# A change to a kernel

A Trainium2 kernel in raw Bass. Each change is traced through the code before it is run; then its result is given, and at the end why.

## The kernel

This version passes the check below. Parts that the changes do not touch are left out, as marked.

~~~python
from contextlib import ExitStack
import concourse.bass as bass
from concourse import mybir
P = 128
N = 1250
T = -(-N // P)
NP = T * P
LAST = N - (T - 1) * P
E = 41250
ET = -(-E // P)
D = 768
KD = D // P
H, HID = 4, 256
HC = H * HID
KH = HC // P
HS = HID + 2
XS = D + 2
WSCALE = 64.0
LN_EPS = 1e-5
# ... lines 20 to 33 stand in the diff
KS = 2 * NP
PAD_DST = 2000
RANGE_BIG = 1024.0
F16_EXACT = 2048
C1 = 5
W1C = C1 * P
PSLOTS = 5
# ... lines 41 to 52 left out
KB = 1024
def gnn_program(nc, x, src, dst, W0, b0, W1, a_src1, a_dst1, b1, g1, be1, Wr1, br1,
                W2, a_src2, a_dst2, b2, g2, be2, Wr2, br2, out):
    dt = mybir.dt
    f32, f16, bf16, i32, i16, u16 = dt.float32, dt.float16, dt.bfloat16, dt.int32, dt.int16, dt.uint16
    ALU, AX, ACT = mybir.AluOpType, mybir.AxisListType, mybir.ActivationFunctionType
    ds = bass.ds
    bytes_of = {f32: 4, i32: 4, f16: 2, bf16: 2, i16: 2, u16: 2}
    with ExitStack() as ctx:
        def sem(name):
            return ctx.enter_context(nc.semaphore(name))
        ARENA = 207 * KB
        arena = ctx.enter_context(nc.sbuf_tensor("arena", [P, ARENA // 4], f32))
        psum = ctx.enter_context(nc.psum_tensor("psum", [P, 8 * 512], f32))
        def at(byte, shape, dtype, parts=P):
            n = 1
            for s in shape:
                n *= s
            size = n * bytes_of[dtype]
            assert byte % 4 == 0 and byte + size <= ARENA, (byte, shape)
            v = arena[0:parts, byte // 4:byte // 4 + -(-size // 4)]
            if dtype != f32:
                v = v.bitcast(dtype)
            v = v[:, 0:n]
            if len(shape) == 2:
                v = v.rearrange("p (a b) -> p a b", a=shape[0])
            elif len(shape) == 3:
                v = v.rearrange("p (a b c) -> p a b c", a=shape[0], b=shape[1])
            return v
        pos = 0
        def small(shape, dtype, parts=P):
            nonlocal pos
            v = at(pos, shape, dtype, parts)
            n = 1
            for s in shape:
                n *= s
            pos += -(-n * bytes_of[dtype] // 4) * 4
            return v
        ident = small([P], f32)
        ident_w = small([P + P - WD], f16)
        ident_h = ident_w[:, P - WD:]
        ones_h = small([2], f16)
        half = small([T], f32)
        flag_i = small([1], i32)
        over = small([1], f32)
        ones_f = small([1], f32)
        deg = small([T], f32)
        deg_hi = small([T], f32)
        dinv = small([T], f32)
        stats = small([2, 6], f32)
        mv = small([2], f32)
        veps = small([1], f32)
        rstd = small([1], f32)
        stats2 = small([C2, 2 * 6], f32)
        mv2 = small([C2, 2], f32)
        veps2 = small([C2], f32)
        rstd2 = small([C2], f32)
        late_pos = pos
        asd_w = small([8, T], f32)
        asd = small([8, T], f32)
        as_s = small([4, T], f32)
        mx = small([4, T], f32)
        zz = small([4, T], f32)
        mm = small([4, T], f32)
# ... lines 117 to 123 stand in the diff
        endm1 = small([1], f32, NB)
        tmm = small([2, EG], f32)
        rows_sb = small([P], f32, 80)
        assert pos <= 4 * KB, pos
        par_rows = at(4 * KB, [4, HC], f32)
        CT = at(20 * KB, [T, NP], u16)
        assert T * NP * 2 == 25 * KB
# ... lines 131 to 141 stand in the diff
        w0_lo = at(195 * KB, [KD, D], f16)
        src_i = at(156 * KB, [EG, P], i32)
        dst_i = at(156 * KB + 1536, [EG, P], i32)
        hi_i = at(159 * KB, [EG, P], i32)
        lo_i = at(159 * KB + 1536, [EG, P], i32)
        dst_f = at(162 * KB, [EG, P], f32)
        key_f = at(162 * KB + 1536, [EG, P], f32)
        lo_f = at(165 * KB, [EG, P], f32)
        t_io = at(20 * KB, [EG * P], f32, NB)
        r_a = at(22 * KB, [EG * P], f32, NB)
# ... lines 152 to 162 stand in the diff
        hs_hi = at(95 * KB, [T, D], f16)
        hs_lo = at(110 * KB, [T, D], f16)
        x_sb = at(126 * KB, [T, D], f32)
        h_sb = at(156 * KB, [T, D], f32)
        y0 = at(186 * KB, [2, D], f32)
        x1_sb = x_sb
        neg = at(70 * KB, [T, NP], bf16)
        x1t_hi = at(95 * KB, [KD, NP], f16)
        x1t_lo = at(110 * KB, [KD, NP], f16)
        w1_hi = at(156 * KB, [KD, HC], f16)
        w1_lo = at(168 * KB, [KD, HC], f16)
# ... lines 174 to 177 left out
        wr1_hi = at(126 * KB, [KD, HC], f16)
        wr1_lo = at(138 * KB, [KD, HC], f16)
# ... lines 180 to 188 left out
        h1t_hi = [at((b + 2 * j) * KB, [KH, P], f16) for b in (146, 95) for j in range(C1)]
        h1t_lo = [at((b + 2 * j) * KB, [KH, P], f16) for b in (156, 105) for j in range(C1)]
        uv_row = [[at(b * KB + 2560 * i, [W1C], f32) for i in range(2)] for b in (180, 166)]
        w2 = [at((45 + 3 * k if k < KH - 1 else 186) * KB, [2, D], f16) for k in range(KH)]
        wst2 = [at(172 * KB, [D], f32), at(175 * KB, [D], f32)]
        wr2_hi = [at(126 * KB + 1536 * k, [D], f16) for k in range(KH)]
        wr2_lo = [at(81 * KB + 256 + 1536 * k, [D], f16) for k in range(KH)]
        wstr2 = [at(115 * KB, [D], f32), at(118 * KB, [D], f32)]
        xl2_hi = at(66 * KB, [T, XS], f16)
        xl2_lo = at(189 * KB, [T, XS], f16)
# ... lines 199 to 211 left out
        pp_hi = [at(166 * KB + KB * i, [W2C], f16) for i in range(P2SLOTS)]
        pp_lo = [at(166 * KB + KB * i + 512, [W2C], f16) for i in range(P2SLOTS)]
        y2 = [at(95 * KB + 3 * KB * i, [D], f32) for i in range(2)]
        y3 = [at(101 * KB + 3 * KB * i, [D], f32) for i in range(2)]
        r2_ld = [at(107 * KB, [D], f32), at(110 * KB, [D], f32)]
        asd2 = asd[:, 0:2, :].rearrange("p a t -> p (a t)")
        uv2 = uv[:, 0:2, :].rearrange("p a t -> p (a t)")
# ... lines 219 to 225 stand in the diff
        p_tr = [psum[:, 3072:3072 + D], psum[:, 0:D]]
        p_rows = bank(1, P, 80)
        p_x = [psum[:, 1024 + 1024 * i:2048 + 1024 * i] for i in range(2)]
        p_att = psum[:, 0:512 * C1].rearrange("p (j n) -> p j n", j=C1)
        p_h = psum[:, 512 * 6:512 * 8]
        p_att2 = [psum[:, 2048 * i:2048 * i + 2048].rearrange("p (j n) -> p j n", j=C2) for i in range(2)]
# ... lines 232 to 236 left out
        uv_d = nc.dram_tensor("uv_scratch", [8 * NP], f32).ap()
        as2_d = nc.dram_tensor("as2_scratch", [2 * NP], f32).ap()
        uv2_d = nc.dram_tensor("uv2_scratch", [2 * NP], f32).ap()
        def everywhere(row):
# ... lines 241 to 247 stand in the diff
            x1_tr x1t_hi_ok x1t_lo_ok as_ok as_tr as_rows as_dram asr0 asr1 max_ok
            xl_done xl_read xl_ones r1_done r1_read r1_sb r1_out0 r1_out1 neg_out
            uv_free uv_ok uv_tr uv_rows uv_dram uvr0 uvr1 ex_ok g_ok pf_ok p_free rsum_ok att_read
            ln_var ln_rstd h1_ok h1_tr h1t_hi_ok h1t_lo_ok r_in0 r_in1
# ... lines 252 to 259 left out
        def step_count():
            here, before = 0, 0
            def steps_done(new=0):
                nonlocal here
                here += new
                return here + before
# ... lines 266 to 270 left out
            def leave_loop(outside, rounds, steps):
                nonlocal here, before
                assert here - outside[0] == steps, (here - outside[0], steps)
# ... lines 274 to 276 left out
        W_ROWS = [(W0, KD), (W1, KD), (Wr1, KD), (W2, KH), (Wr2, KH)]
        W_FIRST = [sum(k for _, k in W_ROWS[:i]) for i in range(5)]
        W_STAGE = [wst0, wst1, wstr1, wst2, wstr2]
        W_PARTS = [[[hi[:, k, :] for k in range(kn)], [lo[:, k, :] for k in range(kn)]]
                   for hi, lo, kn in ((w0_hi, w0_lo, KD), (w1_hi, w1_lo, KD), (wr1_hi, wr1_lo, KD))] + [
                       [[w2[k][:, m, :] for k in range(KH)] for m in range(2)], [wr2_hi, wr2_lo]]
        @block.sync
        def _(sp):
# ... lines 285 to 291 left out
            def weights(i, ks=None):
                for k in ks if ks is not None else range(W_ROWS[i][1]):
                    q = W_FIRST[i] + k
                    slots = len(W_STAGE[i])
                    before = q - (slots if k >= slots else 6)
                    if before >= 0:
                        sp.wait_ge(S["w_hi"], before + 1)
                        sp.wait_ge(S["w_lo"], before + 1)
                    sp.dma_start(W_STAGE[i][k % slots], W_ROWS[i][0][k * P:(k + 1) * P, :]).then_inc(S[f"w_in{q % 6}"], 16)
            for t in range(T):
                if t == 2:
                    weights(0)
# ... lines 304 to 308 left out
            sp.wait_ge(S["h_done"], T)
            weights(1)
# ... lines 311 to 317 left out
            weights(2)
# ... lines 319 to 343 left out
            weights(3, [0, 1])
# ... lines 345 to 349 left out
            weights(3, [2, 3])
            rows(1, 3)
            weights(3, [4])
            residual(4)
            residual(5)
            weights(3, [5, 6, 7])
# ... lines 356 to 358 left out
            weights(4)
# ... lines 360 to 386 left out
            sp.dma_start(out[(T - 1) * P:N, :], y3[(T - 1) % 2][0:LAST]).then_inc(S["out_dma"], 16)
            sp.wait_ge(S["out_dma"], 16 * (T + 1))
        @block.gpsimd
        def _(pool):
# ... lines 391 to 397 stand in the diff
                pool.iota(thr[:, c:c + 1], [[0, 1]], base=c * WD, channel_multiplier=WD,
                          allow_small_or_imprecise_dtypes=True).then_inc(S["iotas"], 1)
            pool.iota(t_io, [[1, EG * P]], base=0, **loose).then_inc(S["iotas"], 1)
            pool.memset(ident, 0.0).then_inc(S["ident_ok"], 1)
            pool.memset(ident_w, 0.0).then_inc(S["ident_ok"], 1)
            pool.wait_ge(S["ident_ok"], 2)
            for m, shift in ((ident, 0), (ident_w, P - WD)):
                pool.affine_select(out=m, in_=m, compare_op=ALU.not_equal, fill=1.0, base=shift,
                                   pattern=[[-1, P + shift]], channel_multiplier=1).then_inc(S["ident_ok"], 1)
            pool.memset(x_sb[:, T - 1, :], 0.0).then_inc(S["pads"], 1)
            pool.memset(zero_h, 0.0).then_inc(S["iotas"], 1)
# ... lines 409 to 411 left out
            def param(name, row, slot, n=HC):
                pool.dma_start(par_rows[:, slot, 0:n], everywhere(row)).then_inc(S[name], 16)
            flat = "h c -> (h c)"
            pool.wait_ge(S["blk_done"], NB)
# ... lines 416 to 430 left out
            pool.wait_ge(S["w_lo"], W_FIRST[2])
# ... lines 432 to 439 left out
            for t in range(T):
                pool.wait_ge(S["r1_read"], t + 3)
                pool.tensor_tensor(r_st[t % 2], r_st[t % 2], par_rows[:, 3, :], ALU.add).then_inc(S["r1_sb"], 1)
# ... lines 443 to 452 left out
            for t in range(T):
# ... lines 454 to 456 left out
                if t == C1 - 1:
                    pool.wait_ge(S["p_free"], 2 * H * T)
                    pool.wait_ge(S["w_lo"], W_FIRST[4])
# ... lines 460 to 473 left out
            for part, row in enumerate((u2_row, v2_row)):
                pool.dma_start(row, everywhere(uv2_d[part * NP:(part + 1) * NP])).then_inc(S["uvr2"], 16)
# ... lines 476 to 487 left out
        def _(pe):
            pe.wait_ge(S["ident_ok"], 4)
            pe.wait_ge(S["keys_prep"], 4)
            for g in range(EG):
                pe.transpose(p_key[:, g * P:(g + 1) * P], key_f[:, g, :], ident)
                last = pe.transpose(p_lo3[:, g * P:(g + 1) * P], lo_f[:, g, :], ident)
            last.then_inc(S["keys_tr"], 1)
            for g in range(EG):
                for m, o in enumerate((p_min, p_max)):
                    last = pe.matmul(o[:, g * P:(g + 1) * P], tmm[:, m, g:g + 1].to_broadcast([P, NB]), ident,
                                     start=True, stop=True)
            last.then_inc(S["tile_rows"], 1)
            def transposes(t):
                pe.wait_ge(S[f"x_in{t}"], 16)
                if t >= 2:
                    pe.wait_ge(S["h_read"], t - 1)
                else:
                    pe.wait_ge(S["ident_ok"], 4)
                for k in range(KD):
                    last = pe.transpose(p_out[t % 2][:, k * P:(k + 1) * P], x_sb[:, t, k * P:(k + 1) * P], ident)
                last.then_inc(S["x_tr"], 1)
# ... lines 509 to 511 left out
            for c in range(2):
                last = pe.matmul(p_rng[:, c * NB:(c + 1) * NB], span[:, c:c + 1], ident[0:NB, 0:NB], start=True, stop=True)
            last.then_inc(S["ranges_t"], 1)
            def product(o, lhs, rhs, t, kn, width, ks=None):
                for k in ks or range(kn):
                    for n, part in enumerate(lhs):
                        for m, w in enumerate(rhs[:2 - n]):
                            for a in range(0, width, 512):
                                b = min(a + 512, width)
# ... lines 521 to 551 stand in the diff
                    pe.wait_ge(S[made], t + 1 if n else (t + 1) * SUBS)
                    for k in range(T):
# ... lines 554 to 574 stand in the diff
            pe.matmul(p_flag, over, ones_f, start=True, stop=True).then_inc(S["flag_done"], 1)
            pe.wait_ge(S["flag_ok"], 1)
            big = pe.alloc_register("big_counts")
            pe.reg_load(big, flag_i[0:1, 0:1])
            pe.sem_inc(S["gcn_read"], 2)
            with pe.Fori(0, T // 2) as i:
                for par in range(2):
                    t = i * 2 + par
                    pe.wait_ge(S["gcn_read"], t + 1)
                    def aggregate(counts, k, low=False):
                        for n, part in enumerate((hs_hi, hs_lo)):
                            for a, b in ((0, 512), (512, D)):
                                ins = pe.matmul(p_out[par][:, a:b], counts, part[:, k, a:b],
# ... lines 588 to 590 left out
                    for k in range(T - 1):
                        pe.wait_ge(S["hs_lo_ok"], k + 1)
                        aggregate(c_hi[:, k, ds(t * P, P)], k)
# ... lines 594 to 597 left out
                    aggregate(c_hi[:, T - 1, ds(t * P, P)], T - 1).then_inc(S["gcn_done"], 1)
            def masks():
                pe.wait_ge(S["gcn_read"], T + 2)
                for t in range(T):
                    if t >= 2:
                        pe.wait_ge(S["neg_ok"], t - 1)
                    for k in range(T):
                        last = pe.transpose(p_neg[t % 2][:, k * P:(k + 1) * P], c_hi[:, k, t * P:(t + 1) * P], ident_h)
                    last.then_inc(S["neg_tr"], 1)
# ... lines 607 to 610 left out
            for what, t in X1_ORDER:
                if what == "tr":
                    pe.wait_ge(S["x1_ok"], t + 1)
                    pe.wait_ge(S["x1t_lo_ok"], t + 1)
                    for k in range(KD):
                        last = pe.transpose(p_tr[t % 2][:, k * P:(k + 1) * P], x1_sb[:, t, k * P:(k + 1) * P], ident)
                    last.then_inc(S["x1_tr"], 1)
                    if t == 1:
                        masks()
                else:
                    pe.wait_ge(S["w_lo"], W_FIRST[2])
                    pe.wait_ge(S["x1t_lo_ok"], t + 3)
                    pe.wait_ge(S["xl_read"], t + 1)
                    product(p_x[t % 2], (x1t_hi, x1t_lo), (w1_hi, w1_lo), t, KD, HC).then_inc(S["xl_done"], 1)
            pe.wait_ge(S["w_lo"], W_FIRST[3])
# ... lines 626 to 629 left out
            def r1_tile(t, par):
                pe.wait_ge(S["r1_read"], t + 1)
                product(p_x[par], (x1t_hi, x1t_lo), (wr1_hi, wr1_lo), t, KD, HC).then_inc(S["r1_done"], 1)
# ... lines 633 to 655 left out
            def h1_transposes(t):
# ... lines 657 to 659 left out
                for k in range(KH):
                    last = pe.transpose(p_h[:, k * P:(k + 1) * P], att[t][:, k * P:(k + 1) * P], ident)
                last.then_inc(S["h1_tr"], 1)
            def attend1(n):
                ch, k = n // T, n % T
                pe.wait_ge(S["pf_ok"], n + 1)
                for j in range(C1):
                    if k == 0 and ch:
                        pe.wait_ge(S["att_read"], (ch - 1) * C1 + j + 1)
                    last = pe.matmul(p_att[:, j, 0:HID + 1], pf[n % PSLOTS][:, j * P:(j + 1) * P],
                                     xl[ch % H][:, k, 0:HID + 1], start=(k == 0), stop=(k == T - 1))
                last.then_inc(S["p_free"], 1)
# ... lines 672 to 678 left out
            pe.wait_ge(S["w_lo"], W_FIRST[4])
# ... lines 680 to 683 left out
            pe.wait_ge(S["w_lo"], W_FIRST[4] + KH)
# ... lines 685 to 699 left out
            def attend(c, k, j):
                for m, (p, xl2, w) in enumerate(((pp_hi, xl2_hi, D + 1), (pp_hi, xl2_lo, D), (pp_lo, xl2_hi, D + 1))):
                    for a, b in ((0, 512), (512, w)):
                        ins = pe.matmul(psum[:, ds((c % 2) * 2048 + j * 1024 + a, b - a)],
# ... lines 704 to 706 left out
            with pe.Fori(0, T // C2 - 1) as c:
                pe.wait_ge(S["att2_read"], c + 1)
                for k in range(T):
                    pe.wait_ge(S["pl2_ok"], c * T + k + 1)
                    for j in range(C2):
                        last = attend(c, k, j)
                    last.then_inc(S["p2_free"], 1)
            c = T // C2 - 1
            pe.wait_ge(S["att2_read"], c + 1)
            for j in range(C2):
                for k in range(T):
                    pe.wait_ge(S["pl2_ok"], c * T + k + 1)
                    last = attend(c, k, j)
                last.then_inc(S["last_done"], 1)
        @block.scalar
        def _(act):
            awaited = act.alloc_register("awaited")
            def cast(out_, in_, signal, scale=1.0):
                act.activation(out_, in_, ACT.Copy, scale=scale).then_inc(signal, 1)
            def weights(i, ks=None):
                for k in ks if ks is not None else range(W_ROWS[i][1]):
                    q = W_FIRST[i] + k
                    act.wait_ge(S[f"w_in{q % 6}"], 16 * (q // 6 + 1))
                    cast(W_PARTS[i][0][k], W_STAGE[i][k % len(W_STAGE[i])], S["w_hi"], WSCALE)
            def xt_high(t):
                act.wait_ge(S["x_tr"], t + 1)
                cast(xt_hi[:, :, t * P:(t + 1) * P], p_out[t % 2].rearrange("p (k n) -> p k n", k=KD), S["xt_hi_ok"])
# ... lines 734 to 749 stand in the diff
                act.activation(hs_hi[:, t, :], h_sb[:, t, :], ACT.Copy, scale=dinv[:, t:t + 1]).then_inc(S["hs_hi_ok"], 1)
            act.wait_ge(S["hs_lo_ok"], T)
            weights(1)
            for what, t in X1_ORDER:
                if what == "tr":
                    act.wait_ge(S["x1_tr"], t + 1)
                    cast(x1t_hi[:, :, t * P:(t + 1) * P], p_tr[t % 2].rearrange("p (k n) -> p k n", k=KD), S["x1t_hi_ok"])
                else:
                    weights(2, WR1_AT.get(t, ()))
            act.sem_inc(S["uv_free"], 2)
            for t in range(T):
# ... lines 761 to 764 left out
                cast(r_st[t % 2], p_x[t % 2], S["r1_read"], 1 / WSCALE)
# ... lines 766 to 768 left out
            def xl2_high(t):
                act.wait_ge(S["xl2_done"], t + 1)
                cast(xl2_hi[:, t, 0:D], p_x[t % 2][:, 0:D], S["xl2_hi_ok"], 1 / WSCALE)
            def h1_high(t):
                act.wait_ge(S["h1_tr"], t + 1)
                cast(h1t_hi[t], p_h.rearrange("p (k n) -> p k n", k=KH), S["h1t_hi_ok"])
# ... lines 775 to 779 left out
            def exps(n):
# ... lines 781 to 787 left out
                for e, row, a in ((e1, uv_row[ch % 2][0], asd), (e2, uv_row[ch % 2][1], as_s)):
                    act.activation(e[s], row, ACT.Exp, bias=a[:, ch % H, k:k + 1]).then_inc(S["ex_ok"], 1)
            for n in range(H * T):
                exps(n)
            for n in range(H * T):
                if n in W2_AT:
                    k = W2_AT.index(n)
                    act.wait_ge(S["p_free"], (H + 1 + (k > 2) + (k == KH - 1)) * T)
                    weights(3, [k])
# ... lines 797 to 805 left out
            for t in range(C1, T):
                xl2_high(t)
                for k in range(2 * (t - C1), min(2 * (t - C1) + 2, KH)):
                    weights(4, [k])
# ... lines 810 to 812 left out
            with act.Fori(0, T // C2) as c:
                def high2(k):
# ... lines 815 to 820 left out
                    cast(pp_hi[k % P2SLOTS], ppf[k % ESLOTS], S["ph2_ok"])
                for k in range(T):
# ... lines 823 to 825 left out
                    for e, row, a in ((ee1, u2_row, asd), (ee2, v2_row, as_s)):
                        act.activation(e[k % ESLOTS], row[:, ds(c * W2C, W2C)], ACT.Exp, bias=a[:, 0, k:k + 1]).then_inc(S["ex2_ok"], 1)
# ... lines 828 to 831 left out
        def _(dve):
            steps_done, enter_loop, leave_loop = step_count()
            awaited = dve.alloc_register("awaited")
            def weights(i, ks=None):
                for k in ks if ks is not None else range(W_ROWS[i][1]):
                    q = W_FIRST[i] + k
                    dve.wait_ge(S[f"w_in{q % 6}"], 16 * (q // 6 + 1))
                    dve.wait_ge(S["w_hi"], q + 1)
                    dve.scalar_tensor_tensor(W_PARTS[i][1][k], W_STAGE[i][k % len(W_STAGE[i])], WSCALE, W_PARTS[i][0][k],
                                             ALU.mult, ALU.subtract).then_inc(S["w_lo"], 1)
# ... lines 842 to 846 left out
            dve.tensor_scalar(lo_i, src_i, P - 1, None, ALU.bitwise_and).then_inc(S["dve"], 1)
            dve.wait_ge(S["dve"], steps_done(1))
            dve.scalar_tensor_tensor(key_f, hi_i, float(KS), dst_f, ALU.mult, ALU.add).then_inc(S["keys_prep"], 1)
            dve.tensor_copy(lo_f, lo_i).then_inc(S["keys_prep"], 1)
            dve.tensor_reduce(tmm[:, 0, :], dst_f, axis=AX.X, op=ALU.min).then_inc(S["keys_prep"], 1)
# ... lines 852 to 861 stand in the diff
            dve.wait_ge(S["iotas"], IOTAS)
            dve.tensor_scalar(r_a, p_max, thr[:, 0:1], None, ALU.is_ge).then_inc(S["dve"], 1)
            dve.wait_ge(S["dve"], steps_done(1))
            dve.scalar_tensor_tensor(r_b, p_min, thr[:, 1:2], r_a, ALU.is_lt, ALU.mult).then_inc(S["dve"], 1)
            dve.wait_ge(S["dve"], steps_done(1))
            dve.scalar_tensor_tensor(r_c, r_b, -RANGE_BIG, t_io, ALU.mult, ALU.add).then_inc(S["dve"], 1)
            dve.wait_ge(S["dve"], steps_done(1))
            dve.scalar_tensor_tensor(r_d, t_io, 1.0, r_b, ALU.add, ALU.mult).then_inc(S["dve"], 1)
# ... lines 870 to 874 left out
            dve.tensor_scalar(span[:, 0:1], span[:, 0:1], RANGE_BIG, None, ALU.add).then_inc(S["dve"], 1)
# ... lines 876 to 878 left out
            dve.tensor_scalar(endm1, span[:, 1:2], -1.0, None, ALU.add).then_inc(S["dve"], 1)
# ... lines 880 to 884 left out
            first_t, end_t = range_t[:, 0:NB], range_t[:, NB:2 * NB]
            dve.tensor_tensor(groups, end_t, first_t, ALU.subtract).then_inc(S["dve"], 1)
            dve.wait_ge(S["dve"], steps_done(1))
            dve.tensor_scalar(groups, groups, float(G - 1), float(G_INVERSE), ALU.add, ALU.mult).then_inc(S["dve"], 1)
            dve.wait_ge(S["dve"], steps_done(1))
            dve.tensor_scalar(groups, groups, G_SHIFT, None, ALU.arith_shift_right).then_inc(S["dve"], 1)
            dve.wait_ge(S["dve"], steps_done(1))
            dve.tensor_scalar(g_tiles, groups, float(G), None, ALU.mult).then_inc(S["dve"], 1)
            dve.tensor_scalar(g_latest, groups, float(-G), float(ETP), ALU.mult, ALU.add).then_inc(S["dve"], 1)
            dve.wait_ge(S["dve"], steps_done(2))
            dve.tensor_copy(n_groups, groups).then_inc(S["dve"], 1)
            steps_done(1)
            dve.tensor_tensor(first_t, first_t, g_latest, ALU.min).then_inc(S["dve"], 1)
# ... lines 898 to 925 stand in the diff
                    def pairs(v, width):
# ... lines 927 to 953 stand in the diff
            dve.tensor_copy(deg_hi, p_deg[:, 0:T]).then_inc(S["dve"], 1)
            dve.wait_ge(S["dve"], steps_done(1))
            dve.tensor_tensor(deg, p_deg[:, T:2 * T], deg_hi, ALU.add).then_inc(S["dinv_ok"], 1)
            dve.wait_ge(S["dinv_ok"], 1)
            dve.tensor_scalar(zz[:, 0, :], deg, float(F16_EXACT), None, ALU.is_gt).then_inc(S["dve"], 1)
# ... lines 959 to 963 left out
            for t in range(T):
                dve.wait_ge(S["hs_hi_ok"], t + 1)
                dve.scalar_tensor_tensor(hs_lo[:, t, :], h_sb[:, t, :], dinv[:, t:t + 1], hs_hi[:, t, :],
                                         ALU.mult, ALU.subtract).then_inc(S["hs_lo_ok"], 1)
            def moments(y, width, signal):
# ... lines 969 to 974 left out
                dve.tensor_scalar(veps, mv[:, 1:2], LN_EPS, None, ALU.add).then_inc(signal, 1)
            dve.wait_ge(S["par_b0"], 16)
            for t in range(T):
                xt, y = x_sb[:, t, :], y0[:, t % 2, :]
                dve.wait_ge(S["gcn_done"], t + 1)
                dve.scalar_tensor_tensor(y, p_out[t % 2], dinv[:, t:t + 1], xt, ALU.mult, ALU.add).then_inc(S["gcn_read"], 1)
                dve.wait_ge(S["gcn_read"], t + 3)
                dve.tensor_tensor(y, y, par_rows[:, 2, 0:D], ALU.add).then_inc(S["dve"], 1)
# ... lines 983 to 985 left out
                dve.tensor_scalar(xt, y, mv[:, 0:1], rstd, ALU.subtract, ALU.mult).then_inc(S["x1_ok"], 1)
                dve.wait_ge(S["x1_ok"], t + 1)
                if 2 <= t < 2 + KD:
                    weights(1, [t - 2])
            def masks():
                for t in range(T):
                    dve.wait_ge(S["neg_tr"], t + 1)
                    dve.tensor_scalar(neg[:, t, :], p_neg[t % 2], 0.0, NEG_BIG, ALU.is_equal, ALU.mult).then_inc(S["neg_ok"], 1)
            def max_as(row, col, t, out_, mask):
                dve.wait_ge(S["dve"], steps_done() - 1)
                dve.tensor_tensor_reduce(out=out_, in0=mask, in1=row, scale=1.0, scalar=NEG_BIG,
                                         op0=ALU.add, op1=ALU.max, accum_out=mx[:, col, t:t + 1]).then_inc(S["dve"], 1)
                steps_done(1)
            def project(t, heads, width, psum_, junk_, rows=(0, 1)):
                if t:
                    dve.wait_ge(S["dve"], steps_done())
                for j in range(2 * heads):
                    a = slice(j % heads * width, (j % heads + 1) * width)
                    ins = dve.tensor_tensor_reduce(out=junk_[:, j, :], in0=psum_[:, a], in1=par_rows[:, rows[j // heads], a], scale=1.0,
                                                   scalar=0.0, op0=ALU.mult, op1=ALU.add, accum_out=asd_w[:, j, t:t + 1])
# ... lines 1006 to 1009 left out
            for what, t in X1_ORDER:
                if what == "tr":
                    dve.wait_ge(S["x1t_hi_ok"], t + 1)
                    dve.tensor_tensor(x1t_lo[:, :, t * P:(t + 1) * P], p_tr[t % 2].rearrange("p (k n) -> p k n", k=KD),
# ... lines 1014 to 1016 left out
                else:
# ... lines 1018 to 1021 left out
                    for i, pair in enumerate(xl_pairs):
                        cols = slice(2 * i * HID, 2 * (i + 1) * HID)
                        ins = dve.scalar_tensor_tensor(pair[:, :, t, 0:HID], p_x[t % 2][:, cols].rearrange("p (h n) -> p h n", h=2), 1 / WSCALE,
                                                       par_rows[:, 2, cols].rearrange("p (h n) -> p h n", h=2), ALU.mult, ALU.add)
                    ins.then_inc(S["xl_read"], 1)
                    weights(2, WR1_AT.get(t, ()))
            dve.wait_ge(S["dve"], steps_done())
            dve.tensor_scalar(asd, asd_w, 1 / WSCALE, None, ALU.mult).then_inc(S["as_ok"], 1)
            dve.wait_ge(S["as_ok"], 1)
            dve.tensor_scalar(as_s, asd[:, 0:H, :], SLOPE, None, ALU.mult).then_inc(S["dve"], 1)
# ... lines 1032 to 1046 left out
            def shifts(heads, signal):
                ad, z, m = asd[:, heads:2 * heads, :], zz[:, 0:heads, :], mm[:, 0:heads, :]
                dve.tensor_tensor(z, mx[:, 0:heads, :], ad, ALU.add).then_inc(S["dve"], 1)
                dve.wait_ge(S["dve"], steps_done(1))
                dve.scalar_tensor_tensor(m, z, SLOPE, z, ALU.mult, ALU.max).then_inc(S["dve"], 1)
# ... lines 1052 to 1054 left out
                dve.scalar_tensor_tensor(uv[:, heads:2 * heads, :], ad, SLOPE, m, ALU.mult, ALU.subtract).then_inc(signal, 1)
# ... lines 1056 to 1059 left out
            def xl2_low(t):
# ... lines 1061 to 1065 left out
                dve.scalar_tensor_tensor(xl2_lo[:, t, 0:D], p_x[t % 2][:, 0:D], 1 / WSCALE, xl2_hi[:, t, 0:D],
                                         ALU.mult, ALU.subtract).then_inc(S["xl2_lo_ok"], 1)
            def sums(ch):
                dve.wait_ge(S["p_free"], (ch + 1) * T)
                dve.tensor_scalar(ssum, p_att[:, :, HID:HID + 1].rearrange("p j n -> p (j n)"), SOFTMAX_EPS, None, ALU.add).then_inc(S["dve"], 1)
# ... lines 1071 to 1074 left out
            def make_weights(n):
# ... lines 1076 to 1083 left out
                dve.scalar_tensor_tensor(pf[n % PSLOTS], e1[s], 1.0, CT[:, k, ds(ch // H * W1C, W1C)],
                                         ALU.min, ALU.mult).then_inc(S["pf_ok"], 1)
# ... lines 1086 to 1088 left out
            def norm_start(t):
# ... lines 1090 to 1092 left out
                dve.scalar_tensor_tensor(y, y, mv[:, 0:1], par_rows[:, 1, :], ALU.subtract, ALU.mult).then_inc(S["dve"], 1)
                steps_done(1)
            def norm_end(t):
# ... lines 1096 to 1098 left out
                dve.scalar_tensor_tensor(y, y, rstd, par_rows[:, 0, :], ALU.mult, ALU.add).then_inc(S["dve"], 1)
                dve.wait_ge(S["dve"], steps_done(1))
                dve.wait_ge(S[f"r_in{t % 2}"], (t // 2 + 1) * 16)
                dve.scalar_tensor_tensor(y, y, 0.0, r_ld[t % 2], ALU.max, ALU.add).then_inc(S["h1_ok"], 1)
# ... lines 1103 to 1109 left out
            for n in range(H * T):
                if n - 1 in W2_AT:
                    weights(3, [W2_AT.index(n - 1)])
# ... lines 1113 to 1130 left out
            for t in range(C1, T):
                xl2_low(t)
                weights(4, range(2 * (t - C1), min(2 * (t - C1) + 2, KH)))
            dve.wait_ge(S["dve"], steps_done())
            dve.tensor_scalar(asd[:, 0:2, :], asd_w[:, 0:2, :], 1 / WSCALE, None, ALU.mult).then_inc(S["as2_ok"], 1)
            dve.wait_ge(S["as2_ok"], 1)
            dve.tensor_scalar(as_s[:, 0, :], asd[:, 0, :], SLOPE, None, ALU.mult).then_inc(S["dve"], 1)
# ... lines 1138 to 1142 left out
            dve.tensor_tensor(par_rows[:, 3, 0:D], par_rows[:, 3, 0:D], par_rows[:, 2, 0:D], ALU.add).then_inc(S["dve"], 1)
            dve.wait_ge(S["dve"], steps_done(1))
            for t in range(T):
                dve.wait_ge(S[f"xb_in{t % 2}"], 16 * (t // 2 + 1))
                dve.tensor_tensor(xb_ld[t % 2], xb_ld[t % 2], par_rows[:, 3, 0:D], ALU.add).then_inc(S["dve"], 1)
# ... lines 1148 to 1151 left out
                dve.scalar_tensor_tensor(r2_st[t % 2], p_x[t % 2][:, 0:D], 1 / WSCALE, xb_ld[t % 2],
                                         ALU.mult, ALU.add).then_inc(S["r2_sb"], 1)
# ... lines 1154 to 1167 left out
            def make_p(c, first=False):
# ... lines 1169 to 1171 left out
                for k in range(T):
# ... lines 1173 to 1180 left out
                    dve.scalar_tensor_tensor(ppf[s], ee1[s], 1.0, CT[:, k, ds(c * W2C, W2C)],
                                             ALU.min, ALU.mult).then_inc(S["pf2_ok"], 1)
                low2(T - 2)
                low2(T - 1)
            def moments2(js, n):
# ... lines 1186 to 1196 left out
                dve.tensor_scalar(veps2[:, js[0]:js[-1] + 1], mv2[:, js[0]:js[-1] + 1, 1:2].rearrange("p j a -> p (j a)"), LN_EPS, None,
                                  ALU.add).then_inc(S["ln2_var"], 1)
            def finish(c, js, n):
                first, end = js[0], js[-1] + 1
                acc = psum[:, ds((c % 2) * 2048, 2048)].rearrange("p (j n) -> p j n", j=C2)
                dve.tensor_scalar(ssum[:, first:end], acc[:, first:end, D:D + 1].rearrange("p j n -> p (j n)"), SOFTMAX_EPS, None, ALU.add).then_inc(S["dve"], 1)
# ... lines 1203 to 1205 left out
                for j in js:
                    ins = dve.scalar_tensor_tensor(y2[j], acc[:, j, 0:D], rsum[:, j:j + 1], par_rows[:, 0, 0:D], ALU.mult, ALU.add)
# ... lines 1208 to 1215 left out
                for j in js:
                    dve.wait_ge(S[f"r2_in{j}"], (c + 1) * 16)
                    dve.scalar_tensor_tensor(y2[j], y2[j], rstd2[:, j:j + 1], r2_ld[j], ALU.mult, ALU.add).then_inc(S["r2_used"], 1)
# ... lines 1219 to 1222 left out
                for j in js:
                    dve.tensor_scalar(y3[j], y2[j], mv2[:, j, 0:1], rstd2[:, j:j + 1], ALU.subtract, ALU.mult).then_inc(S["out_ok"], 1)
# ... lines 1225 to 1252 left out
~~~

## The check

Each version is built for the chip and then run in the instruction-level simulator with its race detector on. The run must end, and the outputs must be finite and agree with the reference within bounds. A version can fail by a data race, a semaphore race, a deadlock, NaN or inf, wrong values, a read of memory that it has not written, or a refusal by the build. The simulator fills memory that was never written with NaN and refuses most reads of bytes that still belong to an earlier tile. The race detector takes semaphore waits and drains, with what follows from them, as order. Queue order serves between TensorE's matmuls and transposes, except in the row-tile case below; on another engine it does not order a compute instruction's write after an earlier compute instruction's read, whatever the distance. It also counts as data races, when nothing orders them, two engines on one PSUM bank and 32-partition quadrant, reads included; two matmuls from different row tiles of one tiling mode into one bank and quadrant; and two Pool instructions in which different Q7 cores both read or both write the same 16 partitions, the cores being counted from each operand's start partition. A wait on an engine's compute instruction covers its earlier compute instructions. Most reads of SBUF or PSUM bytes last written under another tensor's name are refused, padding included.

## Change 1, to the kernel above

~~~diff
--- before.py
+++ after.py
@@ -20,14 +20,19 @@
 SOFTMAX_EPS = 1e-16
 SLOPE = 0.2
 NEG_BIG = -3e38
-WD = 32
+WD = 16
 NB = NP // WD
 SUBS = P // WD
-G = 10
+G = 6
 GP = G // 2
+KSLOTS, CSLOTS = 4, 3
 ETP = -(-ET // G) * G
 IOTAS = 8
-TAIL = 3
+TAIL = 1
+PACK = 10
+W_LAG = 2
+def pieces_until(b):
+    return max(0, min(b + 1 - W_LAG, KD)) if b < SUBS else KD + (b + 1 - SUBS) * (T - 1) * KD // (NB - SUBS)
 G_SHIFT = 18
 G_INVERSE = -(-2 ** G_SHIFT // G)
 EG = -(-ET // P)
@@ -117,7 +122,6 @@
         uv = small([8, T], f32)
         ssum = small([C1], f32)
         rsum = small([C1], f32)
-        range_i = small([2 * NB], i32, 1)
         n_groups = small([NB], i32, 1)
         thr = small([2], f32, NB)
         span = small([2], f32, NB)
@@ -131,11 +135,16 @@
         assert 4 * ETP <= 16 * 10 * T and pos >= late_pos + 16 * 10 * T
         zero_h = at(125 * KB, [T * WD], f16)
         lo_s = at(late_pos, [2 * ETP], i16)
-        key_s = at(88 * KB, [2 * ETP], i16)
-        ring_key = [at(4 * KB + i * G * T * WD * 2, [GP, T * WD, 2], f16) for i in range(2)]
-        ring_lo = [at(4 * KB + 2 * G * T * WD * 2, [GP, P, 2], f16), at(204 * KB, [GP, P, 2], f16)]
-        lo_io = at(4 * KB + 2 * G * T * WD * 2 + G * P * 2, [P, 2], i16)
-        key_io = at(90 * KB, [SUBS, T * WD, 2], i16)
+        key_s = [at(204 * KB + 4 * ETP * i, [2 * ETP], i16) for i in range(2)]
+        packed = at(204 * KB + 8 * ETP, [NB], i32, 1)
+        RING = G * (T * WD + P) * 2
+        ring_key = [at(4 * KB + i * RING, [GP, T * WD, 2], f16) for i in range(KSLOTS)]
+        ring_lo = [at(4 * KB + i * RING + G * T * WD * 2, [GP, P, 2], f16) for i in range(KSLOTS)]
+        lo_io = at(125 * KB + 512, [P, 2], i16)
+        KEY_IO = 4 * T * WD
+        key_io = [at((17 * KB + 512 if j < SUBS // 2 else 92 * KB + 512 - SUBS // 2 * KEY_IO) + j * KEY_IO, [T * WD, 2], i16)
+                  for j in range(SUBS)]
+        assert KSLOTS * RING <= 13 * KB + 512 and SUBS // 2 * KEY_IO <= 2 * KB + 512
         xt_hi = at(95 * KB, [KD, NP], f16)
         xt_lo = at(110 * KB, [KD, NP], f16)
         w0_hi = at(186 * KB, [KD, D], f16)
@@ -152,11 +161,8 @@
         r_b = at(24 * KB, [EG * P], f32, NB)
         r_c = at(26 * KB, [EG * P], f32, NB)
         r_d = at(28 * KB, [EG * P], f32, NB)
-        range_t = at(30 * KB, [2 * NB], i32, 1)
-        groups = at(30 * KB + 320, [NB], i32, 1)
-        g_tiles = at(30 * KB + 480, [NB], i32, 1)
-        g_latest = at(30 * KB + 640, [NB], i32, 1)
-        odd = at(30 * KB + 800, [NB], i32, 1)
+        range_t, range_at, groups, g_tiles, g_latest, odd, first_up = [
+            at(30 * KB + KB * i, [2 * NB if i == 0 else NB], i32, 1) for i in range(7)]
         wst0 = [at((70 + 3 * i) * KB, [D], f32) for i in range(KD)]
         c_hi = at(45 * KB, [T, NP], f16)
         c_lo = at(70 * KB, [T, NP], f16).rearrange("p t (k n) -> p t k n", k=T)
@@ -219,7 +225,7 @@
         def bank(i, n=512, parts=P):
             return psum[0:parts, 512 * i:512 * i + n]
         p_key, p_lo3, p_min, p_max, p_rng = bank(4, EG * P), bank(5, EG * P), bank(6, EG * P, NB), bank(7, EG * P, NB), bank(4, 2 * NB, 1)
-        p_c = [bank(5, T * WD), bank(6, T * WD)]
+        p_c = [bank(4 + i, T * WD) for i in range(CSLOTS)]
         p_deg, p_flag = bank(7, 2 * T), psum[0:1, 512 * 7 + 32:512 * 7 + 33]
         p_neg = [psum[:, 512 * i:512 * i + NP // 2].bitcast(f16) for i in (4, 2)]
         p_out = [psum[:, 1024 * i:1024 * i + D] for i in range(2)]
@@ -241,7 +247,7 @@
             return row.rearrange("(a n) -> a n", a=1).to_broadcast([P, row.shape[0]])
         S = {n: sem(n) for n in """
             pads edges iotas ident_ok keys_prep keys_tr tile_rows ranges_f ranges_t ranges_i key_shift
-            keys_ready0 keys_ready1 keys_free0 keys_free1 blk_done ct_ok blk_free
+            keys_ready0 keys_ready1 keys_ready2 keys_ready3 keys_free0 keys_free1 keys_free2 keys_free3 blk_done ct_ok blk_free
             x_in0 x_in1 x_in2 x_in3 x_in4 x_in5 x_in6 x_in7 x_in8 x_in9 x_tr xt_hi_ok xt_lo_ok h_done h_read hs_hi_ok hs_lo_ok
             w_in0 w_in1 w_in2 w_in3 w_in4 w_in5 w_hi w_lo clo_ok deg_done dinv_ok over_ok flag_done flag_ok
             neg_tr neg_ok gcn_done gcn_read gcn_var gcn_rstd x1_ok x1_out
@@ -391,7 +397,7 @@
             pool.memset(src_i[:, 2, :], 0).then_inc(S["pads"], 1)
             pool.memset(dst_i[:, 2, :], PAD_DST).then_inc(S["pads"], 1)
             loose = dict(channel_multiplier=0, allow_small_or_imprecise_dtypes=True)
-            pool.iota(key_io[:, 0].rearrange("p (k w) c -> p k w c", k=T), [[KS, T], [1, WD], [0, 2]], base=0,
+            pool.iota(key_io[0].rearrange("p (k w) c -> p k w c", k=T), [[KS, T], [1, WD], [0, 2]], base=0,
                       channel_multiplier=0).then_inc(S["iotas"], 1)
             pool.iota(lo_io, [[1, P], [0, 2]], base=0, channel_multiplier=0).then_inc(S["iotas"], 1)
             for c in range(2):
@@ -521,31 +527,32 @@
                                 ins = pe.matmul(o[:, a:b], part[:, k, ds(t * P, P)], w[:, k, a:b],
                                                 start=(k == 0 and n == 0 and m == 0), stop=(k == kn - 1 and n == 1))
                 return ins
-            def project_nodes(t, ks):
-                if 0 in ks:
-                    pe.wait_ge(S["w_lo"], KD)
+            def project_nodes(t, k):
+                if t == 0:
+                    pe.wait_ge(S["w_lo"], k + 1)
+                if k == 0:
                     pe.wait_ge(S["xt_lo_ok"], t + 1)
-                last = product(p_out[t % 2], (xt_hi, xt_lo), (w0_hi, w0_lo), t, KD, D, ks)
-                if KD - 1 in ks:
+                last = product(p_out[t % 2], (xt_hi, xt_lo), (w0_hi, w0_lo), t, KD, D, [k])
+                if k == KD - 1:
                     last.then_inc(S["h_done"], 1)
             rounds = pe.alloc_register("pe_rounds")
-            counts = [pe.alloc_register(f"pe_groups{i}") for i in range(2)]
+            counts = [pe.alloc_register(f"pe_groups{i}") for i in range(KSLOTS)]
             def count_block(b):
-                slot = b % 2
+                slot, o = b % KSLOTS, p_c[b % CSLOTS]
                 pe.reg_load(rounds, n_groups[0:1, b:b + 1])
                 end = pe.snap(rounds, min_val=1, max_val=ETP // G)
-                if b >= 2:
-                    pe.wait_ge(S["blk_free"], b - 1)
-                pe.matmul(p_c[slot], zero_h[:, 0:P], zero_h, start=True, stop=False)
+                if b >= CSLOTS:
+                    pe.wait_ge(S["blk_free"], b - CSLOTS + 1)
+                pe.matmul(o, zero_h[:, 0:P], zero_h, start=True, stop=False)
                 with pe.Fori(0, end):
                     pe.wait_ge(S[f"keys_ready{slot}"], counts[slot])
                     for i in range(G):
-                        last = pe.matmul(p_c[slot], ring_lo[slot][:, i // 2, :, i % 2], ring_key[slot][:, i // 2, :, i % 2],
+                        last = pe.matmul(o, ring_lo[slot][:, i // 2, :, i % 2], ring_key[slot][:, i // 2, :, i % 2],
                                          start=False, stop=False)
                     last.then_inc(S[f"keys_free{slot}"], 1)
                     pe.reg_add(counts[slot], counts[slot], 1)
                 t, row = b // SUBS, b % SUBS * WD
-                pe.matmul(p_c[slot][:, t * WD:(t + 1) * WD], ident_w[0:WD, P - WD - row:2 * P - WD - row], ident_h[0:WD, 0:WD],
+                pe.matmul(o[:, t * WD:(t + 1) * WD], ident_w[0:WD, P - WD - row:2 * P - WD - row], ident_h[0:WD, 0:WD],
                           start=False, stop=True).then_inc(S["blk_done"], 1)
             def degrees(t):
                 for n, made in ((0, "blk_free"), (1, "clo_ok")):
@@ -554,21 +561,20 @@
                         c = c_lo[:, t, k, :] if n else c_hi[:, k, t * P:(t + 1) * P]
                         last = pe.matmul(p_deg[:, n * T + t:n * T + t + 1], c, ones_h[:, 0:1], start=(k == 0), stop=(k == T - 1))
                 last.then_inc(S["deg_done"], 1)
-            project_nodes(0, range(KD))
             pe.wait_ge(S["ranges_i"], 1)
             pe.wait_ge(S["iotas"], IOTAS)
-            for i in range(2):
+            for i in range(KSLOTS):
                 pe.sem_inc(S[f"keys_free{i}"], 1)
                 pe.reg_mov(counts[i], 2)
-            for t in range(T):
-                for j in range(SUBS):
-                    count_block(t * SUBS + j)
-                    if j == 0 and t + 2 < T:
-                        transposes(t + 2)
-                    if t + 1 < T:
-                        project_nodes(t + 1, range(j * KD // SUBS, (j + 1) * KD // SUBS))
-                    if j == 2 and 1 <= t <= T - TAIL:
-                        degrees(t - 1)
+            for b in range(NB):
+                count_block(b)
+                t, j = b // SUBS, b % SUBS
+                if j == 0 and 1 <= t < T - 1:
+                    transposes(t + 1)
+                for q in range(pieces_until(b - 1) if b else 0, pieces_until(b)):
+                    project_nodes(q // KD, q % KD)
+                if j == SUBS - 1 and 1 <= t <= T - TAIL:
+                    degrees(t - 1)
             for t in range(T - TAIL, T):
                 degrees(t)
             pe.wait_ge(S["over_ok"], 1)
@@ -734,16 +740,16 @@
             xt_high(0)
             xt_high(1)
             weights(0)
-            for t in range(T):
-                act.wait_ge(S["h_done"], t + 1)
-                cast(h_sb[:, t, :], p_out[t % 2], S["h_read"], 1 / WSCALE)
-                for j in range(SUBS):
-                    b = t * SUBS + j
-                    act.wait_ge(S["blk_done"], b + 1)
-                    for m, signal in ((CT, "ct_ok"), (c_hi, "blk_free")):
-                        cast(m[:, :, b * WD:(b + 1) * WD], p_c[b % 2].rearrange("p (k j) -> p k j", k=T), S[signal])
-                    if j == 0 and t + 2 < T:
-                        xt_high(t + 2)
+            for b in range(NB):
+                t, j = b // SUBS, b % SUBS
+                act.wait_ge(S["blk_done"], b + 1)
+                for m, signal in ((CT, "ct_ok"), (c_hi, "blk_free")):
+                    cast(m[:, :, b * WD:(b + 1) * WD], p_c[b % CSLOTS].rearrange("p (k j) -> p k j", k=T), S[signal])
+                if j == 0 and 1 <= t < T - 1:
+                    xt_high(t + 1)
+                if j == SUBS - 1:
+                    act.wait_ge(S["h_done"], t + 1)
+                    cast(h_sb[:, t, :], p_out[t % 2], S["h_read"], 1 / WSCALE)
             act.wait_ge(S["h_read"], T)
             act.wait_ge(S["dinv_ok"], 2)
             for t in range(T):
@@ -852,10 +858,10 @@
             dve.tensor_reduce(tmm[:, 1, :], dst_f, axis=AX.X, op=ALU.max).then_inc(S["keys_prep"], 1)
             dve.wait_ge(S["iotas"], 1)
             for j in range(1, SUBS):
-                dve.tensor_scalar(key_io[:, j], key_io[:, 0], float(j * WD), None, ALU.add).then_inc(S["dve"], 1)
+                dve.tensor_scalar(key_io[j], key_io[0], float(j * WD), None, ALU.add).then_inc(S["dve"], 1)
             dve.wait_ge(S["keys_tr"], 1)
             for shift in range(2):
-                dve.tensor_copy(key_s[:, shift * ETP:(shift + 1) * ETP], p_key[:, shift:shift + ETP]).then_inc(S["dve"], 1)
+                dve.tensor_copy(key_s[0][:, shift * ETP:(shift + 1) * ETP], p_key[:, shift:shift + ETP]).then_inc(S["dve"], 1)
                 dve.tensor_copy(lo_s[:, shift * ETP:(shift + 1) * ETP], p_lo3[:, shift:shift + ETP]).then_inc(S["dve"], 1)
             steps_done(SUBS + 3)
             dve.wait_ge(S["tile_rows"], 1)
@@ -898,28 +904,28 @@
             dve.wait_ge(S["dve"], steps_done(1))
             dve.tensor_scalar(odd, first_t, 1, None, ALU.bitwise_and).then_inc(S["dve"], 1)
             dve.wait_ge(S["dve"], steps_done(1))
-            dve.scalar_tensor_tensor(range_i[:, 0:NB], odd, float(ETP - 1), first_t, ALU.mult, ALU.add).then_inc(S["dve"], 1)
-            dve.wait_ge(S["dve"], steps_done(1))
-            dve.tensor_tensor(range_i[:, NB:2 * NB], range_i[:, 0:NB], g_tiles, ALU.add).then_inc(S["ranges_i"], 1)
+            dve.scalar_tensor_tensor(range_at, odd, float(ETP - 1), first_t, ALU.mult, ALU.add).then_inc(S["dve"], 1)
+            dve.wait_ge(S["dve"], steps_done(1))
+            dve.tensor_scalar(first_up, range_at, float((1 << PACK) + 1), None, ALU.mult).then_inc(S["dve"], 1)
+            dve.wait_ge(S["dve"], steps_done(1))
+            dve.scalar_tensor_tensor(packed, g_tiles, float(1 << PACK), first_up, ALU.mult, ALU.add).then_inc(S["ranges_i"], 1)
             def xt_low(t):
                 dve.wait_ge(S["xt_hi_ok"], t + 1)
                 cols = slice(t * P, (t + 1) * P)
                 dve.tensor_tensor(xt_lo[:, :, cols], p_out[t % 2].rearrange("p (k n) -> p k n", k=KD), xt_hi[:, :, cols],
                                   ALU.subtract).then_inc(S["xt_lo_ok"], 1)
-            xt_low(0)
-            xt_low(1)
-            weights(0)
             dve.wait_ge(S["dve"], steps_done())
             dve.wait_ge(S["ranges_i"], 1)
-            counts = [dve.alloc_register(f"dve_groups{i}") for i in range(2)]
-            for i in range(2):
+            counts = [dve.alloc_register(f"dve_groups{i}") for i in range(KSLOTS)]
+            for i in range(KSLOTS):
                 dve.reg_mov(counts[i], 1)
                 dve.sem_inc(S[f"keys_ready{i}"], 1)
             r0, r1 = dve.alloc_register("dve_first"), dve.alloc_register("dve_end")
             def one_hots(b):
-                slot = b % 2
-                dve.reg_load(r0, range_i[0:1, b:b + 1])
-                dve.reg_load(r1, range_i[0:1, b + NB:b + NB + 1])
+                slot, keys = b % KSLOTS, key_s[b // SUBS % 2]
+                dve.reg_load(r0, packed[0:1, b:b + 1])
+                dve.reg_alu(r1, r0, PACK, ALU.logical_shift_right)
+                dve.reg_alu(r0, r0, (1 << PACK) - 1, ALU.bitwise_and)
                 first, end = dve.snap(r0, min_val=0, max_val=2 * ETP - G), dve.snap(r1, min_val=G, max_val=2 * ETP)
                 with dve.Fori(first, end, G) as tile:
                     g = nc.s_assert_within(tile, 0, 2 * ETP - G, skip_runtime_bounds_check_because="the loop ends at 2 ETP at most, in steps of G from its start")
@@ -927,27 +933,29 @@
                         return v[:, ds(g, G)].rearrange("p (a c) -> p a c", c=2).unsqueeze(2).to_broadcast([P, GP, width, 2])
                     dve.wait_ge(S[f"keys_free{slot}"], counts[slot])
                     dve.tensor_tensor(ring_lo[slot], lo_io.unsqueeze(1).to_broadcast([P, GP, P, 2]), pairs(lo_s, P), ALU.is_equal)
-                    dve.tensor_tensor(ring_key[slot], key_io[:, b % SUBS].unsqueeze(1).to_broadcast([P, GP, T * WD, 2]),
-                                      pairs(key_s, T * WD), ALU.is_equal).then_inc(S[f"keys_ready{slot}"], 1)
+                    dve.tensor_tensor(ring_key[slot], key_io[b % SUBS].unsqueeze(1).to_broadcast([P, GP, T * WD, 2]),
+                                      pairs(keys, T * WD), ALU.is_equal).then_inc(S[f"keys_ready{slot}"], 1)
                     dve.reg_add(counts[slot], counts[slot], 1)
             def low_counts(t):
                 dve.wait_ge(S["blk_free"], (t + 1) * SUBS)
                 cols = slice(t * P, (t + 1) * P)
                 dve.tensor_tensor(c_lo[:, t], CT[:, :, cols], c_hi[:, :, cols], ALU.subtract).then_inc(S["clo_ok"], 1)
-            for t in range(T):
-                if t:
-                    for i in range(2):
-                        dve.wait_ge(S[f"keys_ready{i}"], counts[i])
-                    dve.tensor_scalar(key_s, key_s, float(-P), None, ALU.add).then_inc(S["key_shift"], 1)
+            for b in range(NB):
+                t, j = b // SUBS, b % SUBS
+                if t and j == 0:
                     dve.wait_ge(S["key_shift"], t)
-                for j in range(SUBS):
-                    one_hots(t * SUBS + j)
-                    if j == 1 and t + 2 < T:
-                        xt_low(t + 2)
-                    if j == 2 and 1 <= t <= T - TAIL:
-                        low_counts(t - 1)
-            for i in range(2):
-                dve.wait_ge(S[f"keys_ready{i}"], counts[i])
+                one_hots(b)
+                if b < 2:
+                    xt_low(b)
+                elif b < W_LAG + KD:
+                    weights(0, [b - W_LAG])
+                if j == SUBS // 2 and t + 1 < T:
+                    dve.wait_ge(S["blk_done"], t * SUBS)
+                    dve.tensor_scalar(key_s[(t + 1) % 2], key_s[t % 2], float(-P), None, ALU.add).then_inc(S["key_shift"], 1)
+                if j == SUBS // 2 + 1 and 1 <= t < T - 1:
+                    xt_low(t + 1)
+                if j == SUBS // 2 + 2 and 1 <= t <= T - TAIL:
+                    low_counts(t - 1)
             for t in range(T - TAIL, T):
                 low_counts(t)
             dve.wait_ge(S["deg_done"], T)
~~~

### Trace

1. Hunks in order.
 - Constants: WD 32→16, so NB=80 and SUBS=8; G 10→6; KSLOTS 4, CSLOTS 3; TAIL 3→1; PACK and W_LAG are new, with `pieces_until`.
 - Smalls: `range_i` goes.
 - Arena: `key_s` becomes two buffers at 204 KB, then `packed`; four ring slots from 4 KB; `lo_io` at 125.5 KB; `key_io` in two regions; integer rows at 30–36 KB.
 - PSUM: `p_c` on banks 4, 5, 6. Semaphores: ready/free 2 and 3.
 - Pool: iota into `key_io[0]`.
 - PE: `project_nodes`, `count_block`, main loop. ACT: main loop. DVE: packing, `one_hots`, main loop.

2. Sizes. T=10, NP=1280, E=41250, ET=323, ETP=54·6=324, EG=3, EG·P=384. Copies `p_key[:, shift:shift + ETP]` reach column 325, inside 384. The assertion `4 * ETP <= 1600` holds: 1296.
 RING = 6·(160+128)·2 = 3456; four give 13824 = 13 KB+512, equal to the bound. Rings end at 17 KB+512.
 KEY_IO = 640; four give 2560, ending at 20 KB, where CT begins. The second half starts at 92 KB+512 and ends at 95 KB, where xt_hi begins.
 c_lo at 70 KB is 25600 bytes, 70 to 95 KB: it covers key_io[4..7].

3. Does `low_counts` overwrite key_io[4..7] while it is in use? c_lo[:, t] is 2560 bytes at 70 KB+2.5 KB·t. t=9 covers 92.5 to 95 KB. With TAIL=1, in-loop calls are t-1 for t=1..9, thus 0..8, ending at 92.5 KB. Tile 9 is written after the loop. The write follows DVE reads of key_io by one_hots on the same engine, and queue order does not order it. `low_counts(9)` waits `blk_free` ≥ 80: block 79 is cast after PE counted it, and PE waited keys_ready of the last one-hots. That chain covers the reads. Closed.

4. wst0 at 70 + 3i KB, six of 3 KB: 70–88 KB, against c_lo tiles 0..7. low_counts(0) runs in b=14 (t=1, j=6). weights(0,[k]) is called in b=2..7. Its reads of wst0 by DVE must precede low_counts(0) writes: `blk_free` ≥ 8 only, plus later waits. DVE waits at b=12 `blk_done` ≥ 8. weights(0,[5]) at b=7 precedes one_hots(8), and PE waits keys_ready from one_hots(7), which precedes weights(0,[5]) in DVE. low_counts(0) needs a completion after weights 5. one_hots(b) waits keys_free[slot]; b=12 is slot 0, first trip needs the free count of block 8, which PE gave after keys_ready of block 8, a DVE instruction later than weights 5. A wait on a later DVE instruction covers the earlier one. So closed for wst0[0], which weights(0,[0]) read earlier still. ACT reads of wst0: DVE waited `w_hi`.

5. key_s and packed: 204 KB + 8·324=2592; each key_s is 4·324=1296 bytes, two make 2592; packed 320 more, ending 204 KB+2912 < 207 KB. w0_lo at 195 KB is 6·768·2=9216 = 9 KB, ending 204 KB. xl2_lo at 189 KB is 10·770·2=15400, ending at 204 KB+40: overlaps key_s much later, after the counting phase and its many waits.
 lo_io: 125.5 KB, 512 bytes, ending 126 KB where x_sb begins. zero_h at 125 KB is 160·2=320 bytes, ending before 125.5 KB. xt_lo at 110 KB, 15360 bytes, ends at 125 KB. Closed.

6. Smalls: removing 160 ints shrinks pos by 640 bytes; n_groups grows to 80 entries (+160), ident_w grows by 32 bytes, g rows similar. lo_s occupies late_pos on: `pos >= late_pos + 1600` is asserted. asd_w 320, asd 320, as_s 160, mx 160, zz 160, mm 160, uv 320 = 1600 exactly. lo_s is 1296 bytes, up to within uv (starts 1280). zz[:, 0, :] is written after degrees. n_groups is after uv, so clear.

7. Do the integer rows at 30–36 KB collide? range_t 640 bytes; others 320 bytes at 31..36 KB. r_d at 28 KB is 1536 bytes: to 29.5 KB. They lie under CT (20–45 KB), which ACT casts write. CT is [T, NP]: tile k at 20 KB+2.5 KB·k, so block 0's cast touches every k at columns 0..15: rows at 30, 32.5, 35 KB. Are readers done? g_tiles at 33 KB, first_up at 36 KB are read by the `packed` write, which increments `ranges_i`; PE waits for it before counting. `packed` and n_groups are outside CT. Closed.
 Does 30 KB+ stay free earlier? The r rows sit at 20–30 KB, on NB=80 partitions, fine. `rows_sb` is 80 partitions already.

8. Packing: range_at max is 2·ETP−G = 642; packed = g_tiles·1024 + range_at·1025. End = first+g_tiles ≤ 648 <1024, so packed ≤ 648·1024+642 ≈ 664194 < 2^24, exact in fp32. r1 = packed>>10, r0 = packed&1023. Even alignment: first odd goes to first+ETP−1=even, since ETP is 324. Shifted copy index: 324+x holds key x+1, right.
 `dve.reg_load` from packed after `ranges_i` ≥ 1. `first_up` write is waited by steps_done(1). The old `steps_done` bookkeeping is kept: three waits for odd, range_at, first_up.
 groups: (n+5)·G_INVERSE with G_INVERSE = ceil(262144/6)=43691; (324+5)·43691 = 14374339 < 2^24, exact enough; odd product is below 2^24. floor(329/6)=54: 329·43691/262144=54.83, fine.
 first_t = min(first, ETP−n·6) as before; loop lengths with end ≤ ETP.

9. PE ordering in PSUM. p_c banks 4, 5, 6; p_key bank 4, p_lo3 bank 5, p_min 6, p_max 7, p_rng 4. p_deg is bank 7. Earlier readers: DVE reads of p_key precede `ranges_i`; the p_rng read precedes it too. PE waits `ranges_i` first. p_out uses banks 0–1 and 2–3. Banks 4 to 6 are not p_out. p_deg bank 7, one row tile: all K=128. But the permute matmul uses `ident_w[0:WD, ...]`, K=16, previously 32, into p_c after K=128 matmuls in the same bank. A 16-row operand takes row group 0 at partition 0, as 32 rows did; the tiling mode of K=16 is at most 32 rows. The race concerns different row tiles of one tiling mode; K=128 and K=16 are different modes, and the older K=32 case was the same kind. Its output is columns t·16..+16, lhs [16,128]: shifts row j·16. ident_w has P+P−WD=240 columns; slice 112−row to 240−row, row up to 112: 0..128. Diagonal at column = p+112, minus start (112−row) gives row+p. affine_select base `P - WD`, pattern width 240. Right.

10. PE/ACT bank collision on p_c: block b waits `blk_free` ≥ b−2 for b≥3, i.e. block b−3's second cast done; the first cast into CT is earlier on ACT, and a wait covers it. Accepted.

11. Ring slots: slot b%4; counts start at PE 2 with free+1, DVE 1 with ready+1. First trip: DVE waits free ≥1 (seeded); writes, ready=2; PE waits ready ≥2, frees →2; DVE next waits ≥2. One buffer per block parity of four, so within a block DVE and PE alternate. Ring 4..17.5 KB covers par_rows (4–20 KB), which pool loads after `blk_done` ≥ NB. Closed.
 The keys_ready wait with the register-held count is on unique increments: closed for semaphore races.

12. key_s double buffer. At t, j=4: write key_s[(t+1)%2] from key_s[t%2], last read by tile t−1's one_hots. `blk_done` ≥ 8t means PE consumed all of tile t−1's ready increments, so those reads ended. Read of key_s[t%2] needs `key_shift` ≥ t, waited at j=0. Closed. Is blk_done 8t reachable? DVE is at block 8t+4 then, PE needs only issued one-hots for ≤8t−1, unless PE blocks on something DVE owes.

13. Deadlock. pieces_until(b): b<8 gives b−1, max 6: b=2→1 … b=7→6. b≥8: 6+(b−7)·54//72; b=79→60.
 PE loop at b=2: project_nodes(0,0) waits `w_lo` ≥1 and `xt_lo_ok` ≥1. DVE does xt_low(0) after one_hots(0), weights 0 after one_hots(2). PE's range(pieces_until(b−1), pieces_until(b)); b=2 needs weights at b=2. DVE does not depend on PE beyond ring: one_hots(2) uses a fresh slot. ACT: xt_high(0), (1), `weights(0)` all, then blocks. SP must load: x tiles and weights at t==2; staging has six slots, no feedback for W0. PE b=3 needs ACT's blk_free 1, ACT past weights: independent of PE. Fine.
 Transposes: `transposes(t + 1)` at j=0, t=1..8, tiles 2..9. transposes(2) waits `h_read` ≥1 at b=8. ACT casts h_sb(0) after block 7, when h_done ≥1 (PE at b=7 piece 5). xt_high(2) at b=8 ACT. xt_low(2) DVE at b=13 (t=1,j=5). project of node 1 piece 0: b=8 gives 6+0=6; b=9: 6+1=7, so node 1, needing xt_lo_ok ≥2: done at b=1. Node 2 begins with piece 12: 6+(b−7)·0.75 ≥13 at b=17 (7.5→13). DVE xt_low(2) at b=13. Node t begins near b=8t+1, xt_low(t) at b=8(t−1)+5. Node t's end piece 6(t+1): b=8t+7, matching ACT's h_done wait after block 8t+7. PE at b=8t+7 issues count_block first, then pieces, good.

14. p_out WAR: product of node t writes p_out[t%2] after transposes(t) there, and after xt_lo read (xt_lo_ok waited, implying xt_hi). For t=1, p_out[1] fine. transposes(t+1) at 8t waits h_read ≥ t, for p_out[(t+1)%2] of node t−1. Right. ACT reads h of t with node t+1 in other banks.

15. xt_low(t+1) at DVE b=8t+5 waits xt_hi from ACT at block 8t; PE transposes at 8t need h_read t, ACT after 8t−1. No cycle: DVE ahead by 5 blocks blocks only on PE block 8t, whose one-hots are issued. low_counts(t−1) at b=8t+6 waits blk_free 8t. degrees(t−1) at PE b=8t+7 waits clo_ok t: DVE at 8t+6. The order of one_hots(8t+7) is after low_counts; PE count 8t+7 then degrees. Closed.

16. `project_nodes` groups k separately with `start=(k == 0 …)`, and `ks or range(kn)` with [0]: the list [0] is truthy. Matmuls to other banks in between do not disturb the bits; p_deg column groups in bank 7 were so before. p_flag in column 32 after p_deg's 20.
 For t>0 w_lo is not waited, but t=0 covers all six.

17. key_io scaling: DVE's `dve.wait_ge(S["iotas"], 1)` covers key_io[0]; writes into key_io[1..7] counted by steps_done(SUBS+3)=11: 7 + 4 = 11. `key_io` is i16: base max 9·2560+112+15 <32767. PAD_DST 2000 in keys as before; 2000−9·128=848 lies above 127, never matched. Later tile keys shifted negative as before. key_io[4..7] at 92.5 KB+ and c_lo tile 9 settled.

18. thr partitions: NB=80, `base=c*WD, channel_multiplier=WD`; tmm broadcast [P, NB], p_min 80 partitions; span transposed with ident[0:80,0:80]; p_rng 160 columns. `IOTAS = 8` unchanged; count of iotas unaffected. DVE outputs at partition 0. Legal.

19. Riskiest access: DVE's late overwrite of staging and iota bytes by c_lo, closed by the `blk_free` and keys_free chains. Also w0_hi at 186 KB, h_sb 156–186 KB over src_i: h_sb's first cast follows ranges. `dst_f` and others at 156–166.5 KB are read before keys_tr. No fault emerged; the forecast is a pass, with residual doubt in unprinted lines.

Verdict before the run: it passes the check (chance of passing: 77 in 100).

### Result

The version passed the check. It also gave the right result on a Trainium2 chip.

## Why change 1 passed

A near version failed with a data race:

~~~text
PsumBankConflict: PSUM bank conflict (core 0): Activation READ(psum) and the earlier PE WRITE(psum) both use PSUM bank 5, partitions 0-31, and nothing orders them: the earlier instruction is PE instruction #35 and engine Activation is only synchronized with PE instructions through #34.
Prior Instruction I-575 :  PE Matmult out=[dt.float32@psum_set+2816:[[4096, 128], [1, 160]]] in=[dt.float16@arena_set+64000:[[105984, 128], [1, 160]], dt.float16@arena_set+64000:[[105984, 128], [1, 128]]] start_tensor_calc=True stop_tensor_calc=False tile_size=(128, 128) tile_position=(0, 0) 
[cut]
~~~

From that version to this one:

~~~diff
--- before.py
+++ after.py
@@ -26,5 +26,5 @@
 G = 6
 GP = G // 2
-KSLOTS = 4
+KSLOTS, CSLOTS = 4, 3
 ETP = -(-ET // G) * G
 IOTAS = 8
@@ -226,5 +226,5 @@
             return psum[0:parts, 512 * i:512 * i + n]
         p_key, p_lo3, p_min, p_max, p_rng = bank(4, EG * P), bank(5, EG * P), bank(6, EG * P, NB), bank(7, EG * P, NB), bank(4, 2 * NB, 1)
-        p_c = [psum[:, 512 * 5 + 256 * i:512 * 5 + 256 * i + T * WD] for i in range(KSLOTS)]
+        p_c = [bank(4 + i, T * WD) for i in range(CSLOTS)]
         p_deg, p_flag = bank(7, 2 * T), psum[0:1, 512 * 7 + 32:512 * 7 + 33]
         p_neg = [psum[:, 512 * i:512 * i + NP // 2].bitcast(f16) for i in (4, 2)]
@@ -539,19 +539,19 @@
             counts = [pe.alloc_register(f"pe_groups{i}") for i in range(KSLOTS)]
             def count_block(b):
-                slot = b % KSLOTS
+                slot, o = b % KSLOTS, p_c[b % CSLOTS]
                 pe.reg_load(rounds, n_groups[0:1, b:b + 1])
                 end = pe.snap(rounds, min_val=1, max_val=ETP // G)
-                if b >= KSLOTS:
-                    pe.wait_ge(S["blk_free"], b - KSLOTS + 1)
-                pe.matmul(p_c[slot], zero_h[:, 0:P], zero_h, start=True, stop=False)
+                if b >= CSLOTS:
+                    pe.wait_ge(S["blk_free"], b - CSLOTS + 1)
+                pe.matmul(o, zero_h[:, 0:P], zero_h, start=True, stop=False)
                 with pe.Fori(0, end):
                     pe.wait_ge(S[f"keys_ready{slot}"], counts[slot])
                     for i in range(G):
-                        last = pe.matmul(p_c[slot], ring_lo[slot][:, i // 2, :, i % 2], ring_key[slot][:, i // 2, :, i % 2],
+                        last = pe.matmul(o, ring_lo[slot][:, i // 2, :, i % 2], ring_key[slot][:, i // 2, :, i % 2],
                                          start=False, stop=False)
                     last.then_inc(S[f"keys_free{slot}"], 1)
                     pe.reg_add(counts[slot], counts[slot], 1)
                 t, row = b // SUBS, b % SUBS * WD
-                pe.matmul(p_c[slot][:, t * WD:(t + 1) * WD], ident_w[0:WD, P - WD - row:2 * P - WD - row], ident_h[0:WD, 0:WD],
+                pe.matmul(o[:, t * WD:(t + 1) * WD], ident_w[0:WD, P - WD - row:2 * P - WD - row], ident_h[0:WD, 0:WD],
                           start=False, stop=True).then_inc(S["blk_done"], 1)
             def degrees(t):
@@ -745,5 +745,5 @@
                 act.wait_ge(S["blk_done"], b + 1)
                 for m, signal in ((CT, "ct_ok"), (c_hi, "blk_free")):
-                    cast(m[:, :, b * WD:(b + 1) * WD], p_c[b % KSLOTS].rearrange("p (k j) -> p k j", k=T), S[signal])
+                    cast(m[:, :, b * WD:(b + 1) * WD], p_c[b % CSLOTS].rearrange("p (k j) -> p k j", k=T), S[signal])
                 if j == 0 and 1 <= t < T - 1:
                     xt_high(t + 1)
~~~

The place that could most easily have broken is the overlap of PE counting one block while ACT casts another out of PSUM. Here `p_c = [bank(4 + i, T * WD) for i in range(CSLOTS)]` gives blocks in flight banks 4, 5 and 6. `pe.wait_ge(S["blk_free"], b - CSLOTS + 1)` lets PE return to a bank only after both ACT casts of block b-3.

The near version put four slots 256 columns apart, so slots 0 and 1 shared bank 5, and waited on `blk_free` only from block 4. The message prints `psum_set+2816`, which is 2560+256, slot 1 in bank 5. Its 160-column operand at `arena_set+64000` (f16, byte 128000 = 125 KB) is `zero_h`, with `start_tensor_calc=True`: the opening zero matmul, likely of block 1. ACT was synchronized through PE #34 and this is #35, so the read is likely block 0's cast from columns 2560 to 2719. No bytes overlap.

The deciding rule is that two engines on one bank and quadrant need an order, reads included. It stands in the check, the message, and the Trainium skill's PSUM page, which calls the collision a hardware error. The near version on a chip: not run.

The trace in hindsight. The forecast was right. Step 10 decided it, with the banks listed in steps 1 and 9: `blk_free` ≥ b-2 from block 3, one bank per block. It is brief and does not say that neighbouring blocks need different banks, which is what the near version lacked.

Step 6 is false in "removing 160 ints shrinks pos by 640 bytes": before the change NB was 40, so `range_i` held 80 ints, 320 bytes. "g rows similar" is also false: `groups`, `g_tiles` and `g_latest` are placed with `at` and do not move `pos`. The net change is -320+160+32 = -128 bytes.

The other numbers recount. The pass settles step 19's doubt about unprinted lines for this check, and the deadlock question of steps 12 to 15.

To carry over. When a change alters how many PSUM accumulators are in flight, map each slot to its 2 KiB bank, not only its columns, and check that a bank being read by another engine is not written until a wait covers that read.
